# A change to a kernel

A Trainium2 kernel in raw Bass. Each change is traced through the code before it is run; then its result is given, and at the end why.

## The inputs

From the reference program:

~~~python
kernel_name = 'mk_macaron_d1_jaxref_r8_d97eaf'
_drawn_inputs = setup_inputs
def setup_inputs(seed: int=0):
    np.random.seed(seed)
    _w = jnp.asarray
    def _L0_attn_setup():
        import jax, jax.numpy as jnp
        import numpy as np
        HIDDEN = 128
        TILE = 128
        key = jax.random.key(seed)
        ks = jax.random.split(key, 9)
        B, S, D = (2, 512, HIDDEN)
        s = 1.0 / np.sqrt(D)
        return {'batch': jax.random.normal(ks[0], (B, S, D), jnp.float32), 'Wq': jax.random.normal(ks[1], (D, D), jnp.float32) * s, 'bq': jax.random.normal(ks[2], (D,), jnp.float32) * 0.01, 'Wk': jax.random.normal(ks[3], (D, D), jnp.float32) * s, 'bk': jax.random.normal(ks[4], (D,), jnp.float32) * 0.01, 'Wv': jax.random.normal(ks[5], (D, D), jnp.float32) * s, 'bv': jax.random.normal(ks[6], (D,), jnp.float32) * 0.01, 'Wo': jax.random.normal(ks[7], (D, D), jnp.float32) * s, 'bo': jax.random.normal(ks[8], (D,), jnp.float32) * 0.01}
    _L0_attn_in = _L0_attn_setup()
    def _L0_ffn_setup():
        import jax, jax.numpy as jnp
        import numpy as np
        TOP_K = 2
        E = 8
        D = 128
        F = 256
        B, S = (2, 128)
        key = jax.random.key(seed)
        ks = jax.random.split(key, 8)
        sc = 0.02
        return {'x_bsD': jax.random.normal(ks[0], (B, S, D), dtype=jnp.float32), 'router_DE': jax.random.normal(ks[1], (D, E), dtype=jnp.float32) * sc, 'w_in_shared_FD': jax.random.normal(ks[2], (F, D), dtype=jnp.float32) * sc, 'w_out_shared_DF': jax.random.normal(ks[3], (D, F), dtype=jnp.float32) * sc, 'w_swiglu_FD': jax.random.normal(ks[4], (F, D), dtype=jnp.float32) * sc, 'w_in_eDF': jax.random.normal(ks[5], (E, D, F), dtype=jnp.float32) * sc, 'w_swiglu_eDF': jax.random.normal(ks[6], (E, D, F), dtype=jnp.float32) * sc, 'w_out_eFD': jax.random.normal(ks[7], (E, F, D), dtype=jnp.float32) * sc}
    _L0_ffn_in = _L0_ffn_setup()
    _d = {'L0_attn_batch': _L0_attn_in['batch'], 'L0_attn_Wq': _L0_attn_in['Wq'], 'L0_attn_bq': _L0_attn_in['bq'], 'L0_attn_Wk': _L0_attn_in['Wk'], 'L0_attn_bk': _L0_attn_in['bk'], 'L0_attn_Wv': _L0_attn_in['Wv'], 'L0_attn_bv': _L0_attn_in['bv'], 'L0_attn_Wo': _L0_attn_in['Wo'], 'L0_attn_bo': _L0_attn_in['bo'], 'L0_ffn_router_DE': _L0_ffn_in['router_DE'], 'L0_ffn_w_in_shared_FD': _L0_ffn_in['w_in_shared_FD'], 'L0_ffn_w_out_shared_DF': _L0_ffn_in['w_out_shared_DF'], 'L0_ffn_w_swiglu_FD': _L0_ffn_in['w_swiglu_FD'], 'L0_ffn_w_in_eDF': _L0_ffn_in['w_in_eDF'], 'L0_ffn_w_swiglu_eDF': _L0_ffn_in['w_swiglu_eDF'], 'L0_ffn_w_out_eFD': _L0_ffn_in['w_out_eFD']}
    _x0 = _d['L0_attn_batch']
    _d['L0_attn_batch'] = jax.random.normal(jax.random.fold_in(jax.random.key(seed), 1), (16, 512, 128), dtype=_x0.dtype)
    del _x0
    return _d
def setup_inputs(seed=0):
    import zlib
    import numpy as np
    out = dict(_drawn_inputs(seed))
    spreads = {}
    factors = {'L0_attn_bq': 8.0,
     'L0_attn_bk': 8.0,
     'L0_attn_bv': 5.242,
     'L0_attn_bo': 5.433,
     'L0_ffn_router_DE': 8.0,
     'L0_ffn_w_in_shared_FD': 6.836,
     'L0_ffn_w_out_shared_DF': 6.76,
     'L0_ffn_w_swiglu_FD': 6.826,
     'L0_ffn_w_in_eDF': 8.0,
     'L0_ffn_w_swiglu_eDF': 8.0,
     'L0_ffn_w_out_eFD': 8.0}
    for name, (base, spread) in spreads.items():
        noise = np.random.default_rng([zlib.crc32(name.encode()), seed]).standard_normal(out[name].shape)
        drawn = base * np.exp(spread * noise) if base else spread * noise
        out[name] = jnp.asarray(drawn.astype(out[name].dtype))
    for name, factor in factors.items():
        out[name] = (out[name] * factor).astype(out[name].dtype)
    return out
~~~

## The kernel

This version passes the check below. Parts that the changes do not touch are left out, as marked.

~~~python
from contextlib import ExitStack
import concourse.bass as bass
from concourse import mybir
F32 = mybir.dt.float32
F32R = mybir.dt.float32r
BF16 = mybir.dt.bfloat16
I32 = mybir.dt.int32
U32 = mybir.dt.uint32
ACT = mybir.ActivationFunctionType
ALU = mybir.AluOpType
AXX = mybir.AxisListType.X
P = 128
BT = 4
# ... lines 14 to 16 left out
class Steps:
# ... lines 18 to 27 left out
    def mark(self):
        return self.last or (self.sem, self.base + self.n)
    def settle(self):
        self.eng.wait_ge(*self.mark())
    def enter(self, turn, per_turn):
        self.before = self.base + self.n
        self.base, self.n = self.before + turn * per_turn, 0
    def leave(self, turns, per_turn):
        assert self.n == per_turn, f"steps in a turn of the loop: {self.n}, not {per_turn}"
        self.base, self.n = self.before + turns * per_turn, 0
class At:
    def __init__(self, i, buf, uses, total):
        self.i, self.buf, self.uses = i, buf, uses
        self.live = not isinstance(i, int) or 0 <= i < total
def rolled(eng, total, ahead, behind, body, steps=None, per_turn=0, n=2, peel=2):
    first = -(-(behind + peel) // n) * n
    turns = (total - ahead - first) // n
    def peeled(i):
        body(lambda k: At(i + k, (i + k) % n, (i + k) // n, total))
    for i in range(-ahead, first):
        peeled(i)
    with eng.Fori(0, turns) as r:
        if steps:
            steps.enter(r, per_turn)
        for u in range(n):
            body(lambda k: At(first + r * n + (u + k), (first + u + k) % n, r + (first + u + k) // n, total))
        if steps:
            steps.leave(turns, per_turn)
    for i in range(first + turns * n, total + behind):
        peeled(i)
def due(count):
    return not isinstance(count, int) or count > 0
def macaron(nc, batch, wq, bq, wk, bk, wv, bv, wo, bo, router, w_in_sh, w_out_sh, w_sw_sh,
            w_in_e, w_sw_e, w_out_e, out):
    B, S, D = batch.shape
    E, _, F = w_in_e.shape
    N = B * S
    T = N // P
    NB = T // BT
    W = BT * P
    G = S // P
# ... lines 69 to 83 left out
    with ExitStack() as ctx:
# ... lines 85 to 90 left out
        bank = [ctx.enter_context(nc.psum_tensor(f"bank{i}", [P, 512], F32)) for i in range(8)]
# ... lines 92 to 98 left out
        SHH = sb("SHH", [P, 2 * F], F32R)
        SHL = sb("SHL", [P, 2 * F], F32R)
        WOS = sb("WOS", [P, FC, D])
        WT4 = sb("WT4", [P, 4, D])
        RT = sb("RT", [P, E])
        bq_s = sb("bq_s", [P, 1])
        bk_s = sb("bk_s", [P, 1])
        bias_row = sb("bias_row", [1, 2, D])
        one_row = sb("one_row", [1, P])
        ident = sb("ident", [P, P])
        before = sb("before", [P, P], BF16)
# ... lines 110 to 142 left out
        GATE = sb("GATE", [P, 2, BT, TOPK])
# ... lines 144 to 162 left out
        SHH_T = view(FC * W, FC, W)
# ... lines 164 to 166 left out
        KT = view(1536, W)
        PT = view(2048, 2, W)
        OT = view(3072, W)
# ... lines 170 to 173 left out
        H = sb("H", [P, 2, F])
        HT = sb("HT", [P, 2, F])
        Y2 = sb("Y2", [P, 2, TOPK, BT, D])
        big = sb("big", [P, 2, BT, W])
        V = sb("V", [P, 2, G, D])
# ... lines 179 to 181 left out
        R2 = sb("R2", [P, BT, G])
        R3 = sb("R3", [P, BT, 1])
        R4 = sb("R4", [P, BT, 1])
        vec = sem("vector_steps")
        act_s = sem("scalar_steps")
        pool_s = sem("pool_steps")
        k = dict((n, sem(n)) for n in (
            "weights_loaded small_loaded prep_transposed prep_read consts table_done pads_written "
            "stats_done std_done normed xt_turned xt_copied xt_split scored topped tanh_done picked ranked "
            "rank_read gate_done pay0 pay1 placed up0 up1 silu0 silu1 hid0 hid1 down shared_added "
            "xs_turned xs_high xs_low e_up e_silu e_hid e_turned e_copied e_down e_out "
            "a_stats a_std a_normed a_turned a_copied q_made k_made v_made q_ready k_ready v_ready "
            "s_made m_ready probs_ready scaled t_even t_odd c_even c_odd av_made ot_ready proj_made updated "
            "carried_s carried_y kept_split r_stats r_std combined stored_y summed").split())
# ... lines 196 to 208 left out
        def x_block(b):
            return X[:, ds(BT * b.i, BT), :] if not isinstance(b.i, int) else X[:, BT * b.i:BT * b.i + BT, :]
        def cut(buf, at, size):
            return buf[:, at:at + size] if isinstance(at, int) else buf[:, ds(at, size)]
        def cols(buf, b):
            return cut(buf, BT * b.i, BT)
        def tile_of(buf, t):
            return buf[:, t:t + 1, :] if isinstance(t, int) else buf[:, ds(t, 1), :]
        def chunk(ap, j):
            return ap[:, j * P:(j + 1) * P]
# ... lines 219 to 223 left out
        with nc.Block() as block:
# ... lines 225 to 237 left out
            def _(act):
# ... lines 239 to 247 left out
                act.dma_start(bk_s[:, :], bk.rearrange("(d a) -> d a", a=1)).then_inc(small, 16)
                act.dma_start(bias_row[:, 0, :], bv.rearrange("(a d) -> a d", a=1)).then_inc(small, 16)
                act.dma_start(bias_row[:, 1, :], bo.rearrange("(a d) -> a d", a=1)).then_inc(small, 16)
                act.wait_ge(small, 12 * 16)
                act.activation(bq_s[:, :], bq_s[:, :], ACT.Copy, scale=SCALE).then_inc(act_s, 1)
            @block.gpsimd
            def _(pool):
                st = Steps(pool, pool_s)
                for m, v in ((ident, 0.0), (before, 1.0), (ones, 1.0), (one_row, 1.0), (eps_c, EPS), (spare_p, 0.0), (pad_rows, 0.0),
# ... lines 257 to 270 left out
                st.settle()
                st.did(pool.tensor_copy(tile_no[:, :], tile_i[:, :]))
                st.did(pool.tensor_copy(expert_no[:, :], ints[:, E:2 * E]))
                pool.wait_ge(k["consts"], 1)
                st.settle()
                st.did(pool.iota(ints[:, 0:E], pattern=[[CAP, E]], base=0, channel_multiplier=0))
                st.settle()
                st.did(pool.tensor_copy(region[:, :], ints[:, 0:E]))
                st.did(pool.tensor_copy(next_row[:, :], ints[:, 0:E]))
                st.settle()
                st.did(pool.iota(ints[:, 0:1], pattern=[[0, 1]], base=0, channel_multiplier=1))
                st.settle()
                st.did(pool.tensor_copy(part_no[:, :], ints[:, 0:1]))
                st.settle()
                pool.wait_ge(k["pads_written"], 16)
                st.did(pool.iota(ints[:, 0:E], pattern=[[P, E]], base=PADS, channel_multiplier=1))
                st.settle()
                st.did(pool.tensor_copy(pad_rows[:, :, D:D + 1].bitcast(I32), ints[:, 0:E].unsqueeze(2)))
                st.settle()
            @block.tensor
            def _(pe):
                pe.wait_ge(k["small_loaded"], 12 * 16)
                pe.wait_ge(pool_s, 12)
                for c in range(4):
                    pe.transpose(chunk(bank[0], c), wst[:, c, :], ident[:, :])
                for n in range(4):
                    pe.transpose(chunk(bank[1], n), XN[:, 0, n, :], ident[:, :])
                for c in range(FC):
                    mm = pe.transpose(chunk(bank[2], c), wst[:, 4 + c, :], ident[:, :])
                mm.then_inc(k["prep_transposed"], 1)
            @block.vector
            def _(dve):
                st = Steps(dve, vec)
                dve.wait_ge(k["prep_transposed"], 1)
                st.did(dve.tensor_copy(SHT, bank[0][:, :]))
                st.did(dve.tensor_copy(WT4[:, :, :].rearrange("p n d -> p (n d)"), bank[1][:, :]))
                st.did(dve.tensor_copy(WOS[:, :, :].rearrange("p n d -> p (n d)"), bank[2][:, 0:F]))
                st.settle()
                st.did(dve.tensor_copy(SHH[:, :], SHT))
                dve.wait_ge(k["weights_loaded"], 48)
                st.did(dve.tensor_copy(WEH[:, :], stage))
                st.settle()
                st.did(dve.tensor_tensor(SHL[:, :], SHT, SHH[:, :].bitcast(F32), ALU.subtract))
                st.did(dve.tensor_tensor(WEL[:, :], stage, WEH[:, :].bitcast(F32), ALU.subtract))
                st.settle()
                vec_at.append(st.n)
        def xt_bank(done):
            return bank[3 if done else 0]
        def pe_route(pe, b, done):
            n = done + b.i
            pe.wait_ge(k["normed"], n + 1)
# ... lines 322 to 328 stand in the diff
        def pe_score(pe, b, done):
            n = done + b.i
            pe.wait_ge(k["xt_copied"], n + 1)
            if due(n):
                pe.wait_ge(k["rank_read"], n)
            for j in range(BT):
                mm = pe.matmul(bank[1][:, j * E:(j + 1) * E], XT32[:, b.buf, j * P:(j + 1) * P], RT[:, :],
                               start=True, stop=True)
            mm.then_inc(k["scored"], 1)
        def pe_rank(pe, b, done):
            pe.wait_ge(k["picked"], done + b.i + 1)
            rk = bank[1][:, 0:BT * E]
            hot = HOTB[:, :, :].rearrange("p j e -> p (j e)")
            pe.matmul(rk, before[:, :], hot, start=True, stop=False)
            for s in range(1, BT):
                pe.matmul(rk[:, s * E:], ones[:, :], hot[:, 0:(BT - s) * E], start=False, stop=(s == BT - 1))
            tot = bank[1][:, BT * E:(BT + 1) * E]
            for j in range(BT):
                mm = pe.matmul(tot, ones[:, :], hot[:, j * E:(j + 1) * E], start=(j == 0), stop=(j == BT - 1))
            mm.then_inc(k["ranked"], 1)
        def act_copy_xt(act, b, done):
            n = done + b.i
            act.wait_ge(k["xt_turned"], n + 1)
            if due(n - 1):
                act.wait_ge(k["scored"], n - 1)
            if due(n - 1):
                act.wait_ge(k["xt_split"], n - 1)
            act.activation(XT32[:, b.buf, :], xt_bank(done)[:, :], ACT.Copy).then_inc(k["xt_copied"], 1)
        def act_gates(act, b, done):
            n = done + b.i
            act.wait_ge(k["topped"], n + 1)
            if due(n - 1):
                act.wait_ge(k["gate_done"], n - 1)
            act.activation(TNH[:, b.buf, :, :], TOP[:, b.buf, :, 0:TOPK], ACT.Tanh, scale=0.5)\
               .then_inc(k["tanh_done"], 1)
        def act_payload(act, b, done):
            n = done + b.i
            act.wait_ge(k["gate_done"], n + 1)
            if due(BT * TOPK * 16 * (done // 2 + b.uses)):
                act.wait_ge(scattered[b.buf], BT * TOPK * 16 * (done // 2 + b.uses))
            for j in range(BT):
                ins = act.activation(PAY[:, b.buf, 1, j, 0:D], XN[:, b.buf, j, :], ACT.Copy,
                                     scale=GATE[:, b.buf, j, 1:2])
            ins.then_inc(k["pay1"], 1)
        def dve_norm(dve, st, b, done):
            n = done + b.i
            if due(n - 1):
                dve.wait_ge(k["xt_turned"], n - 1)
            if due(n - 1):
                dve.wait_ge(k["pay1"], n - 1)
            for j in range(BT):
                t = BT * b.i + j
                mean = cut(MEAN, t, 1) if done == 0 else MV[:, 1, j, 0:1]
                rstd = cut(RSTD, t, 1) if done == 0 else RST[:, 1, j:j + 1]
                ins = dve.tensor_scalar(XN[:, b.buf, j:j + 1, :], tile_of(X, t), mean, rstd, ALU.subtract, ALU.mult)
            st.signals(ins, k["normed"], n + 1)
        def dve_split(dve, st, b, done):
            dve.wait_ge(k["xt_copied"], done + b.i + 1)
# ... lines 387 to 421 left out
        def dve_payload(dve, st, b, done):
# ... lines 423 to 427 left out
            where = dest[:, :, BT * b.i:BT * b.i + BT] if isinstance(b.i, int) else dest[:, :, ds(BT * b.i, BT)]
# ... lines 429 to 455 left out
        def pe_shared_up(pe, b, done):
# ... lines 457 to 459 left out
            for c in range(FC):
                if due(n):
                    pe.wait_ge(k[f"hid{c}"], n)
                for g in range(2):
# ... lines 464 to 467 left out
                    mm = pe.matmul(ps[:, :], SHH[:, w], hi, start=False, stop=True)
                mm.then_inc(k[f"up{c}"], 1)
# ... lines 470 to 483 left out
        def pe_shared_down(pe, b, done):
# ... lines 485 to 489 left out
            for j in range(BT):
                for c in range(FC):
                    mm = pe.matmul(chunk(bank[6], j), SHH_T[:, c, j * P:(j + 1) * P], WOS[:, c, :],
                                   start=(c == 0), stop=(c == FC - 1))
            mm.then_inc(k["down"], 1)
# ... lines 495 to 499 left out
        with nc.Block() as block:
            @block.sync
            def _(sp):
                def load(at):
# ... lines 504 to 506 left out
                    sp.dma_start(x_block(b), x_t[:, BT * b.i:BT * b.i + BT, :] if isinstance(b.i, int)
                                 else x_t[:, ds(BT * b.i, BT), :]).then_inc(x_loaded[b.buf], 16)
                rolled(sp, NB, 0, 0, load)
            @block.vector
            def _(dve):
# ... lines 512 to 528 left out
                rolled(dve, NB, 0, 0, stats, st, 2 * (BT + 1))
# ... lines 530 to 532 left out
                def body(at):
                    new, b = at(1), at(0)
                    if new.live:
                        dve_norm(dve, st, new, 0)
# ... lines 537 to 546 left out
                rolled(dve, NB, 1, 0, body, st, 2 * (1 + 6 + 1 + 2))
                vec_at[0] = st.base + st.n
            @block.scalar
            def _(act):
                act.wait_ge(k["stats_done"], NB)
                act.activation(STD[:, :], VAR[:, :], ACT.Sqrt, bias=eps_c[:, :]).then_inc(k["std_done"], 1)
                def body(at):
# ... lines 554 to 561 left out
                rolled(act, NB, 1, 0, body)
            @block.tensor
            def _(pe):
                def body(at):
# ... lines 566 to 570 left out
                    if new.live:
                        pe_score(pe, new, 0)
# ... lines 573 to 576 left out
                rolled(pe, NB, 1, 0, body)
            @block.gpsimd
            def _(pool):
                rolled(pool, NB, 0, 0, lambda at: pool_scatter(pool, at(0), 0))
                for s in scattered:
                    pool.wait_ge(s, BT * TOPK * 16 * NB // 2)
        def experts(done):
            first = done == 0
            ffn = 0 if first else 1
            with nc.Block() as block:
                @block.vector
                def _(dve):
# ... lines 589 to 622 left out
                    def body(at):
# ... lines 624 to 642 left out
                    rolled(dve, NT, 2, 2, body, st, 0, n=SLOTS, peel=SLOTS)
                    vec_at[0] = st.base + st.n
                @block.gpsimd
                def _(pool):
# ... lines 647 to 657 left out
                    rolled(pool, NT, 0, 0, send, n=SLOTS)
# ... lines 659 to 676 left out
                def _(act):
                    def body(at):
# ... lines 679 to 685 left out
                        if ld.live:
# ... lines 687 to 689 left out
                            act.activation(HT[:, ld.buf % 2, :], bank[4 + ld.buf % 2][:, 0:F], ACT.Copy)\
                               .then_inc(k["e_copied"], 1)
                        if nx.live:
# ... lines 693 to 695 left out
                            act.activation(XSH[:, nx.buf % 2, :], bank[nx.buf % 2][:, 0:P], ACT.Copy)\
                               .then_inc(k["xs_high"], 1)
                    rolled(act, NT, 2, 1, body, n=SLOTS)
                @block.tensor
                def _(pe):
# ... lines 701 to 704 left out
                    def body(nx, t, ld, od, up_reg, down_reg):
# ... lines 706 to 716 left out
                        if od.live:
# ... lines 718 to 721 left out
                            for c in range(FC):
                                mm = pe.matmul(bank[6 + od.buf % 2][:, 0:D], HT[:, od.buf % 2, c * P:(c + 1) * P],
                                               WOE[:, ds(e * FC * D + c * D, D)], start=(c == 0), stop=(c == FC - 1))
                            mm.then_inc(k["e_down"], 1)
                        if ld.live:
# ... lines 727 to 729 left out
                            for c in range(FC):
                                mm = pe.transpose(chunk(bank[4 + ld.buf % 2], c), H[:, ld.buf % 2, c * P:(c + 1) * P],
                                                  ident[:, :])
                            mm.then_inc(k["e_turned"], 1)
# ... lines 734 to 739 left out
                    def some(lo, hi):
                        of = range(max(lo - 2, 0), min(hi, NT))
                        pe.reg_load(regs[:len(of)], expert_of[0:1, of[0]:of[-1] + 1])
                        for i in range(lo, hi):
                            def at(d):
                                return At(i + d, (i + d) % SLOTS, (i + d) // SLOTS, NT)
                            body(at(2), at(0), at(-1), at(-2), regs[of.index(i)] if i in of else None,
# ... lines 747 to 749 left out
                    with pe.Fori(0, turns) as r:
                        pe.reg_load(regs, expert_of[0:1, ds(r * SLOTS + 2, SLOTS + 2)])
                        for u in range(SLOTS):
                            def at(d):
                                return At(r * SLOTS + (4 + u + d), (4 + u + d) % SLOTS, r + (4 + u + d) // SLOTS, NT)
                            body(at(2), at(0), at(-1), at(-2), regs[u + 2], regs[u])
                    some(4 + turns * SLOTS, NT + 2)
        experts(0)
        def load_y(sp, b, done):
            if due(done + b.i - 1):
                sp.wait_ge(k["combined"], done + b.i - 1)
            src = results_t[:, :, BT * b.i:BT * b.i + BT, :] if isinstance(b.i, int) else results_t[:, :, ds(BT * b.i, BT), :]
            for c in range(TOPK):
                sp.dma_start(Y2[:, b.buf, c, :, :], src[:, c, :, :]).then_inc(y_loaded[b.buf], 8 * 2)
        def up_to(b, more):
            return b.i + more if not isinstance(b.i, int) else min(b.i + more, NB)
        with nc.Block() as block:
            @block.sync
            def _(sp):
                rolled(sp, NB, 0, 0, lambda at: load_y(sp, at(0), 0))
            @block.vector
            def _(dve):
                st = Steps(dve, vec, vec_at[0])
                def maximum(b, a):
                    dve.wait_ge(k["s_made"], BT * b.i + (a + 1))
                    if a == 0 and due(BT * b.i - BT):
                        dve.wait_ge(k["probs_ready"], BT * b.i - BT)
                    st.signals(dve.tensor_reduce(NM[:, b.buf, a, :],
                                                 bank[4 + a % 2][:, :].rearrange("p (g c) -> p g c", c=P),
                                                 AXX, ALU.max, negate=True), k["m_ready"], BT * b.i + (a + 1))
                def normalise(new):
                    if due(new.i):
                        dve.wait_ge(k["a_turned"], new.i)
                    for j in range(BT):
                        ins = dve.tensor_scalar(AN[:, j:j + 1, :], tile_of(X, BT * new.i + j),
                                                MV[:, 0, j, 0:1], RST[:, 0, j:j + 1],
                                                ALU.subtract, ALU.mult)
                    st.signals(ins, k["a_normed"], new.i + 1)
                def add_result(b):
                    dve.wait_ge(k["summed"], b.i + 1)
                    st.signals(dve.tensor_tensor(x_block(b), x_block(b), Y2[:, b.buf, 0, :, :], ALU.add),
                               k["combined"], b.i + 1)
                    return st.mark()
                def moments(b, which, after):
                    dve.wait_ge(*after)
                    carry(dve, 1 + which)
                    for j in range(BT):
                        st.did(dve.bn_stats(ST[:, which, j, :],
                                            tile_of(X, BT * b.i + j).rearrange("p a d -> p (a d)")))
                    return st.mark()
                def mean_var(b, which, after, done_sem):
                    dve.wait_ge(*after)
                    carry(dve, 3 + which)
                    for j in range(BT):
                        ins = dve.bn_aggr(MV[:, which, j, :], ST[:, which, j, :])
                    st.signals(ins, done_sem, b.i + 1)
                def update(c):
                    dve.wait_ge(k["proj_made"], c.i + 1)
                    st.signals(dve.tensor_tensor(x_block(c), bank[3][:, :].rearrange("p (j d) -> p j d", d=D),
                                                 x_block(c), ALU.add), k["updated"], c.i + 1)
                    return st.mark()
                def weight(b, n, after):
                    dve.wait_ge(*after)
                    sm = SUM[:, b.buf, :, :]
                    if n == 0:
                        ins = dve.reciprocal(R1[:, :, :], sm)
                    elif n == 1:
                        ins = dve.tensor_tensor(R2[:, :, :], R1[:, :, :], sm, ALU.mult)
                    elif n == 2:
                        ins = dve.tensor_reduce(R3[:, :, :], R2[:, :, :].unsqueeze(2), AXX, ALU.add)
                    elif n == 3:
                        ins = dve.tensor_scalar(R3[:, :, :], R3[:, :, :], 1e-6, None, ALU.add)
                    elif n == 4:
                        ins = dve.reciprocal(R4[:, :, :], R3[:, :, :])
                    else:
                        ins = dve.tensor_tensor(R2[:, :, :], R1[:, :, :], R4[:, :, :].to_broadcast([P, BT, G]),
                                                ALU.mult)
# ... lines 827 to 891 stand in the diff
                def exps(b, a):
                    act.wait_ge(k["m_ready"], BT * b.i + (a + 1))
                    if a == 0 and due(2 * (b.i - 1)):
                        act.wait_ge(k["t_odd"], 2 * (b.i - 1))
                    for g in range(G):
                        ins = act.activation(big[:, b.buf, a, g * P:(g + 1) * P], chunk(bank[4 + a % 2], g),
                                             ACT.Exp, bias=NM[:, b.buf, a, g:g + 1],
                                             accum_out=SUM[:, b.buf, a, g:g + 1])
                    ins.then_inc(k["probs_ready"], 1)
                def copy_turned(c, g):
                    h = g // 2
                    if g % 2 == 0:
                        act.wait_ge(k["t_even"], 2 * c.i + (h + 1))
                        if due(2 * (2 * c.i + h) - 1):
                            act.wait_ge(k["av_made"], 2 * (2 * c.i + h) - 1)
                        act.activation(PT[:, 0, :], bank[6][:, :], ACT.Copy).then_inc(k["c_even"], 1)
                    else:
                        act.wait_ge(k["t_odd"], 2 * c.i + (h + 1))
                        if due(2 * (2 * c.i + h)):
# ... lines 911 to 917 stand in the diff
                           .then_inc(k["a_std"], 1)
                    if old.live:
                        act.wait_ge(k["r_stats"], old.i + 1)
                        act.activation(SD[:, 1, :], MV[:, 1, :, 1], ACT.Sqrt, bias=eps_c[:, :])\
                           .then_inc(k["r_std"], 1)
                    if out.live:
                        act_gates(act, out, NB)
                    if b.live:
                        exps(b, 0)
                        exps(b, 1)
                    if c.live:
                        copy_turned(c, 0)
                    if b.live:
                        exps(b, 2)
                    if c.live:
                        copy_turned(c, 1)
                    if b.live:
                        exps(b, 3)
                    if c.live:
                        copy_turned(c, 2)
                    if new.live:
                        act.wait_ge(k["a_turned"], new.i + 1)
                        if due(new.i):
                            act.wait_ge(k["v_made"], new.i)
                        act.activation(AXT, bank[0][:, :], ACT.Copy).then_inc(k["a_copied"], 1)
                    if c.live:
                        copy_turned(c, 3)
                    if old.live:
                        act_copy_xt(act, old, NB)
                    if new.live:
                        act.wait_ge(k["q_made"], new.i + 1)
                        if due(BT * new.i):
# ... lines 950 to 974 stand in the diff
                    if a == 0:
                        pe.wait_ge(k["q_ready"], b.i + 1)
                        pe.wait_ge(k["k_ready"], b.i + 1)
                    if due(BT * b.i + (a - 1)):
                        pe.wait_ge(k["probs_ready"], BT * b.i + (a - 1))
                    pe.matmul(bank[4 + a % 2][:, :], QT[:, a * P:(a + 1) * P], KT,
                              start=True, stop=True).then_inc(k["s_made"], 1)
                def turn(c, g):
                    name = ("even", "odd")[g % 2]
                    if g == 0:
                        pe.wait_ge(k["scaled"], BT * (c.i + 1))
                    if due(2 * c.i + g // 2):
                        pe.wait_ge(k["c_" + name], 2 * c.i + g // 2)
                    for a in range(BT):
                        mm = pe.transpose(chunk(bank[6 + g % 2], a), big[:, c.buf, a, g * P:(g + 1) * P],
                                          ident[:, :])
                    mm.then_inc(k["t_" + name], 1)
                def times_values(c, g):
                    name = ("even", "odd")[g % 2]
                    if g == 0:
                        pe.wait_ge(k["v_ready"], c.i + 1)
                        if due(c.i):
                            pe.wait_ge(k["ot_ready"], c.i)
                    pe.wait_ge(k["c_" + name], 2 * c.i + (g // 2 + 1))
# ... lines 999 to 1015 stand in the diff
                    if new.live:
                        pe.wait_ge(k["a_normed"], new.i + 1)
                        if due(new.i):
                            pe.wait_ge(k["v_ready"], new.i)
# ... lines 1020 to 1030 stand in the diff
                    if new.live:
                        pe.wait_ge(k["a_copied"], new.i + 1)
                        if due(BT * new.i - 1):
# ... lines 1034 to 1066 stand in the diff
                                           Y2[:, ahead.buf, 1, :, :], ALU.add).then_inc(k["summed"], 1)
                    if out.live:
                        pool_scatter(pool, out, NB)
# ... lines 1070 to 1076 stand in the diff
        with nc.Block() as block:
            @block.sync
            def _(sp):
                rolled(sp, NB, 0, 0, lambda at: load_y(sp, at(0), NB))
            @block.tensor
            def _(pe):
                def body(at):
                    new, b = at(1), at(0)
                    if new.live:
                        pe_shared_up(pe, new, NB)
                    if b.live:
                        pe_shared_down(pe, b, NB)
                rolled(pe, NB, 1, 0, body)
            @block.scalar
            def _(act):
                def body(at):
                    new, b = at(1), at(0)
                    if new.live:
                        act_shared(act, new, NB)
                    if b.live:
                        act.wait_ge(k["combined"], NB + b.i + 1)
                        act.dma_start(out_t[:, BT * b.i:BT * b.i + BT, :] if isinstance(b.i, int)
                                      else out_t[:, ds(BT * b.i, BT), :], x_block(b)).then_inc(stored[b.buf], 16)
                        act.wait_ge(stored[b.buf], 16 * (b.uses + 1))
                rolled(act, NB, 1, 0, body)
            @block.vector
            def _(dve):
                st = Steps(dve, vec, vec_at[0])
                def body(at):
                    new, b, nxt = at(1), at(0), at(2)
                    if nxt.live:
                        dve_split_kept(dve, st, nxt)
                    if new.live:
                        dve_shared_mul(dve, st, new, NB)
                    if b.live:
                        dve_shared_add(dve, st, b, NB)
                        dve.wait_ge(y_loaded[b.buf], 32 * (NB // 2 + b.uses + 1))
                        st.settle()
                        st.did(dve.tensor_tensor(x_block(b), x_block(b), Y2[:, b.buf, 0, :, :], ALU.add))
                        st.settle()
                        st.signals(dve.tensor_tensor(x_block(b), x_block(b), Y2[:, b.buf, 1, :, :], ALU.add), k["combined"], NB + b.i + 1)
                rolled(dve, NB, 2, 0, body, st, 2 * 2)
_INS = ["L0_attn_batch", "L0_attn_Wq", "L0_attn_bq", "L0_attn_Wk", "L0_attn_bk", "L0_attn_Wv", "L0_attn_bv",
        "L0_attn_Wo", "L0_attn_bo", "L0_ffn_router_DE", "L0_ffn_w_in_shared_FD", "L0_ffn_w_out_shared_DF",
        "L0_ffn_w_swiglu_FD", "L0_ffn_w_in_eDF", "L0_ffn_w_swiglu_eDF", "L0_ffn_w_out_eFD"]
def kernel(**inputs):
    import numpy as np
    import concourse.bacc as bacc
    from concourse.bass_utils import run_bass_kernel_spmd as run
    nc = bacc.Bacc("TRN2", target_bir_lowering=False, num_devices=1)
    arrays, args = {}, []
# ... lines 1128 to 1136 left out
~~~

## The check

Each version is built for the chip and then run in the instruction-level simulator with its race detector on. The run must end, and the outputs must be finite and agree with the reference within bounds. A version can fail by a data race, a semaphore race, a deadlock, NaN or inf, wrong values, a read of memory that it has not written, or a refusal by the build. The simulator fills memory that was never written with NaN and refuses most reads of bytes that still belong to an earlier tile. The race detector takes semaphore waits and drains, with what follows from them, as order. Queue order serves between TensorE's matmuls and transposes, except in the row-tile case below; on another engine it does not order a compute instruction's write after an earlier compute instruction's read, whatever the distance. It also counts as data races, when nothing orders them, two engines on one PSUM bank and 32-partition quadrant, reads included; two matmuls from different row tiles of one tiling mode into one bank and quadrant; and two Pool instructions in which different Q7 cores both read or both write the same 16 partitions, the cores being counted from each operand's start partition. A wait on an engine's compute instruction covers its earlier compute instructions. Most reads of SBUF or PSUM bytes last written under another tensor's name are refused, padding included.

## Change 1, to the kernel above

~~~diff
--- before.py
+++ after.py
@@ -322,7 +322,7 @@
             if due(n):
                 pe.wait_ge(k["xt_copied"], n)
             if done:
-                pe.wait_ge(k["updated"], b.i + 1)
+                pe.wait_ge(k["updated"], b.i + 2 if not isinstance(b.i, int) else min(b.i + 2, NB))
             for j in range(BT):
                 mm = pe.transpose(chunk(xt_bank(done), j), XN[:, b.buf, j, :], ident[:, :])
             mm.then_inc(k["xt_turned"], 1)
@@ -827,65 +827,65 @@
                     st.did(ins)
                     return st.mark()
                 def scale(b, a):
-                    if a == 0:
-                        st.settle()
                     e3 = big[:, b.buf, a, :].rearrange("p (g c) -> p g c", c=P)
                     st.signals(dve.tensor_tensor(e3, e3, R2[:, a, :].unsqueeze(2).to_broadcast([P, G, P]),
                                                  ALU.mult), k["scaled"], BT * b.i + (a + 1))
                 def body(at):
-                    ahead, new, b, c, old, out = at(2), at(1), at(0), at(-1), at(-2), at(-3)
+                    ahead, new, b, c, upd, old, out = (at(d) for d in range(2, -5, -1))
                     if b.live:
                         maximum(b, 0)
                         maximum(b, 1)
                     if new.live:
                         dve.wait_ge(k["a_std"], new.i + 1)
                         st.did(dve.reciprocal(RST[:, 0, :], SD[:, 0, :]))
+                        rst_new = st.mark()
                     if old.live:
                         dve.wait_ge(k["r_std"], old.i + 1)
                         st.did(dve.reciprocal(RST[:, 1, :], SD[:, 1, :]))
-                    st.settle()
-                    if new.live:
+                        rst_old = st.mark()
+                    if c.live:
+                        st.settle()
+                        for a in range(BT):
+                            scale(c, a)
+                    if b.live:
+                        maximum(b, 2)
+                    if new.live:
+                        dve.wait_ge(*rst_new)
                         normalise(new)
-                    if b.live:
-                        maximum(b, 2)
+                    if upd.live:
+                        updated = update(upd)
+                    if b.live:
+                        maximum(b, 3)
+                    if old.live:
+                        dve.wait_ge(*rst_old)
+                        dve_norm(dve, st, old, NB)
                     if out.live:
                         dve_payload(dve, st, out, NB)
-                    if b.live:
-                        maximum(b, 3)
-                    if out.live:
                         dve_place(dve, st, out, NB)
-                    if old.live:
-                        dve_norm(dve, st, old, NB)
                     if ahead.live:
                         added = add_result(ahead)
                     if b.live:
                         r1 = weight(b, 0, (k["probs_ready"], BT * (b.i + 1)))
+                    if upd.live:
+                        seen_u = moments(upd, 1, updated)
+                    if b.live:
+                        r2 = weight(b, 1, r1)
                     if ahead.live:
                         seen = moments(ahead, 0, added)
                     if b.live:
-                        r2 = weight(b, 1, r1)
-                    if c.live:
-                        updated = update(c)
-                    if b.live:
                         r3 = weight(b, 2, r2)
+                    if upd.live:
+                        mean_var(upd, 1, seen_u, k["r_stats"])
+                    if b.live:
+                        r3 = weight(b, 3, r3)
                     if ahead.live:
                         mean_var(ahead, 0, seen, k["a_stats"])
                     if b.live:
-                        r3 = weight(b, 3, r3)
-                    if c.live:
-                        seen = moments(c, 1, updated)
-                    if b.live:
                         r4 = weight(b, 4, r3)
-                    if c.live:
-                        mean_var(c, 1, seen, k["r_stats"])
-                    if b.live:
                         weight(b, 5, r4)
                     if old.live:
                         dve_top(dve, st, old, NB)
-                    if b.live:
-                        for a in range(BT):
-                            scale(b, a)
-                rolled(dve, NB, 2, 3, body, st, 2 * 25)
+                rolled(dve, NB, 2, 4, body, st, 2 * 25)
                 vec_at[0] = st.base + st.n
             @block.scalar
             def _(act):
@@ -911,7 +911,7 @@
                             act.wait_ge(k["av_made"], 2 * (2 * c.i + h))
                         act.activation(PT[:, 1, :], bank[7][:, :], ACT.Copy).then_inc(k["c_odd"], 1)
                 def body(at):
-                    new, b, c, old, out = at(1), at(0), at(-1), at(-2), at(-3)
+                    new, b, c, old, out = at(1), at(0), at(-1), at(-3), at(-4)
                     if new.live:
                         act.wait_ge(k["a_stats"], new.i + 1)
                         act.activation(SD[:, 0, :], MV[:, 0, :, 1], ACT.Sqrt, bias=eps_c[:, :])\
@@ -950,25 +950,23 @@
                             act.wait_ge(k["s_made"], BT * new.i)
                         act.activation(QT, bank[4][:, :], ACT.Identity, bias=bq_s[:, :], scale=SCALE)\
                            .then_inc(k["q_ready"], 1)
+                        act.wait_ge(k["k_made"], new.i + 1)
+                        if due(BT * new.i):
+                            act.wait_ge(k["s_made"], BT * new.i)
+                        act.activation(KT, bank[5][:, :], ACT.Identity, bias=bk_s[:, :]).then_inc(k["k_ready"], 1)
+                        act.wait_ge(k["v_made"], new.i + 1)
+                        if due(4 * (new.i - 1)):
+                            act.wait_ge(k["av_made"], 4 * (new.i - 1))
+                        act.activation(V[:, new.buf, :, :].rearrange("p g d -> p (g d)"), bank[0][:, :], ACT.Copy)\
+                           .then_inc(k["v_ready"], 1)
                     if c.live:
                         act.wait_ge(k["av_made"], 4 * (c.i + 1))
                         if due(c.i):
                             act.wait_ge(k["proj_made"], c.i)
                         act.activation(OT, bank[2][:, :], ACT.Copy).then_inc(k["ot_ready"], 1)
-                    if new.live:
-                        act.wait_ge(k["k_made"], new.i + 1)
-                        if due(BT * new.i):
-                            act.wait_ge(k["s_made"], BT * new.i)
-                        act.activation(KT, bank[5][:, :], ACT.Identity, bias=bk_s[:, :]).then_inc(k["k_ready"], 1)
                     if out.live:
                         act_payload(act, out, NB)
-                    if new.live:
-                        act.wait_ge(k["v_made"], new.i + 1)
-                        if due(4 * (new.i - 1)):
-                            act.wait_ge(k["av_made"], 4 * (new.i - 1))
-                        act.activation(V[:, new.buf, :, :].rearrange("p g d -> p (g d)"), bank[0][:, :], ACT.Copy)\
-                           .then_inc(k["v_ready"], 1)
-                rolled(act, NB, 1, 3, body)
+                rolled(act, NB, 1, 4, body)
             @block.tensor
             def _(pe):
                 def score(b, a):
@@ -999,17 +997,18 @@
                     pe.matmul(bank[2][:, :], V[:, c.buf, g, :], PT[:, g % 2, :], start=(g == 0),
                               stop=(g == G - 1)).then_inc(k["av_made"], 1)
                 def body(at):
-                    new, b, c, old, out = at(1), at(0), at(-1), at(-2), at(-3)
+                    new, b, c, old, out = at(1), at(0), at(-1), at(-3), at(-4)
                     if b.live:
                         score(b, 0)
                         score(b, 1)
+                        score(b, 2)
                     if c.live:
                         turn(c, 0)
                         turn(c, 1)
+                    if b.live:
+                        score(b, 3)
                     if out.live:
                         pe_rank(pe, out, NB)
-                    if b.live:
-                        score(b, 2)
                     if c.live:
                         times_values(c, 0)
                         turn(c, 2)
@@ -1020,11 +1019,10 @@
                         for j in range(BT):
                             mm = pe.transpose(chunk(bank[0], j), AN[:, j, :], ident[:, :])
                         mm.then_inc(k["a_turned"], 1)
-                    if b.live:
-                        score(b, 3)
                     if c.live:
                         times_values(c, 1)
                         turn(c, 3)
+                    if c.live:
                         times_values(c, 2)
                     if old.live:
                         pe_route(pe, old, NB)
@@ -1034,33 +1032,31 @@
                             pe.wait_ge(k["probs_ready"], BT * new.i - 1)
                         pe.matmul(bank[4][:, :], WT4[:, 0, :], AXT, start=True, stop=True)\
                           .then_inc(k["q_made"], 1)
-                    if c.live:
-                        times_values(c, 3)
-                    if new.live:
                         if due(BT * new.i):
                             pe.wait_ge(k["probs_ready"], BT * new.i)
                         pe.matmul(bank[5][:, :], WT4[:, 1, :], AXT, start=True, stop=True)\
                           .then_inc(k["k_made"], 1)
-                    if c.live:
-                        pe.wait_ge(k["ot_ready"], c.i + 1)
-                        pe.wait_ge(k["xt_copied"], NB + c.i)
-                        for j in range(BT):
-                            pe.matmul(chunk(bank[3], j), OT[:, j * P:(j + 1) * P], WT4[:, 3, :], start=True, stop=False)
-                            mm = pe.matmul(chunk(bank[3], j), one_row[:, :], bias_row[:, 1, :], start=False, stop=True)
-                        mm.then_inc(k["proj_made"], 1)
-                    if old.live:
-                        pe_score(pe, old, NB)
-                    if new.live:
                         for j in range(BT):
                             pe.matmul(chunk(bank[0], j), AXT[:, j * P:(j + 1) * P], WT4[:, 2, :],
                                       start=True, stop=False)
                             mm = pe.matmul(chunk(bank[0], j), one_row[:, :], bias_row[:, 0, :], start=False, stop=True)
                         mm.then_inc(k["v_made"], 1)
-                rolled(pe, NB, 1, 3, body)
+                    if c.live:
+                        times_values(c, 3)
+                    if old.live:
+                        pe_score(pe, old, NB)
+                    if c.live:
+                        pe.wait_ge(k["ot_ready"], c.i + 1)
+                        pe.wait_ge(k["xt_copied"], NB + c.i - 1 if not isinstance(c.i, int) else NB + max(c.i - 1, 0))
+                        for j in range(BT):
+                            pe.matmul(chunk(bank[3], j), OT[:, j * P:(j + 1) * P], WT4[:, 3, :], start=True, stop=False)
+                            mm = pe.matmul(chunk(bank[3], j), one_row[:, :], bias_row[:, 1, :], start=False, stop=True)
+                        mm.then_inc(k["proj_made"], 1)
+                rolled(pe, NB, 1, 4, body)
             @block.gpsimd
             def _(pool):
                 def body(at):
-                    ahead, old, out = at(2), at(-2), at(-3)
+                    ahead, old, out = at(2), at(-3), at(-4)
                     if ahead.live:
                         pool.wait_ge(y_loaded[ahead.buf], 32 * (ahead.uses + 1))
                         pool.tensor_tensor(Y2[:, ahead.buf, 0, :, :], Y2[:, ahead.buf, 0, :, :],
@@ -1070,7 +1066,7 @@
                     if old.live:
                         pool.wait_ge(k["xt_copied"], NB + old.i + 1)
                         pool.tensor_copy(cut(XTR, W * old.i, W), XT32[:, old.buf, :]).then_inc(k["xt_split"], 1)
-                rolled(pool, NB, 2, 3, body)
+                rolled(pool, NB, 2, 4, body)
                 for s in scattered:
                     pool.wait_ge(s, BT * TOPK * 16 * NB)
         experts(NT)
~~~

### Trace

1. The hunks, in order.
- `pe_route`: the `updated` wait rises from `b.i + 1` to `b.i + 2`, capped at NB (bank 3).
- Vector body: `old` and `out` move to -3 and -4, and a new `upd` at -2 does `update`, `moments` and `mean_var`. `scale` moves to the next trip on `c`. One `st.settle()` becomes conditional and the one inside `scale` goes. Touched: R1 to R4, RST, MV, ST, big, XN, X. `behind` becomes 4.
- Scalar body: offsets; KT and V copies come before OT.
- Tensor body: offsets; `score(b, 2)` and `score(b, 3)` come earlier; K and V products precede `times_values(c, 3)`; the projection comes last with `xt_copied` at `NB + c.i - 1`.
- Pool body: offsets, `behind` 4.

2. Trip counts. B*S = 8192, T = 64, NB = 16. On the vector queue `first` = ceil(6/2)*2 = 6 and turns = (16-2-6)//2 = 4, so the loop covers 6 to 13 and peeled trips are -2 to 5 and 14 to 19. With behind 3, `first` was also 6. Inside the loop every stage is live (`out` is at least 2, `ahead` at most 15). The set of `did` calls per trip is unchanged (2 reciprocals, 8 statistics, 6 weights, and the helpers), so `2 * 25` holds.

3. Does `scale(c, a)` read the right R2? R2 has one copy. In trip i, `weight(i, 5)` writes it; in trip i+1, `st.settle()` under `c.live` follows a reciprocal `did`, whose wait covers `weight(i, 5)`. Even at i = 16, where `new` is dead, `old` = 13 supplies that reciprocal. `weight(b, 1)` then overwrites R2 after waiting on `r1`, the mark of `weight(b, 0)`, issued after all four scales. R1, R3 and R4 get the same cover. This closes.

4. Buffer `big`. `exps(b, 0)` waits `t_odd` for `2*(b.i-1)`: all turns of b-2, done in trip b-1. Scales of c use the other half. `turn(c, 0)` waits `scaled` at 4*(c+1), now signalled in the same trip. SUM is reused two batches later, behind that same chain through `scaled`. Closed.

5. Statistics. `mean_var(upd)` in trip i-1 raises `r_stats` to i-2; in trip i, `old` = i-3 waits for exactly i-2. `dve_norm(old)` reads MV[:,1] before `mean_var(upd)` overwrites it, and the latter waits `seen_u`, issued after `dve_norm`. RST[:,1] is rewritten the next trip: with b live the `r1` wait covers the reader, and at 16 and 17 `seen_u` does. After 18 nothing rewrites it. For slot 0, `rst_new` orders the reciprocal before `normalise`, and `added` or `seen` cover the overwrite. At trip 17 the `st.settle()` under `c.live` does not run, but `moments` waits on `update`, issued after the earlier `mean_var`, so ST[:,1] is safe.

6. Bank 3, steady state. In trip i: `update(i-2)` reads it, `pe_route(i-3)` writes it, the scalar copy reads it, and the projection of i-1 writes it. The route waits `updated` >= i-1, which is `update(i-2)`. The projection waits `xt_copied` >= NB+i-2, which is the copy of i-3. Trips 16, 17 and 18 give `updated` 15, 16 and min(17,16) = 16. Fine.

7. Bank 3, start. At i = 2, `old` = -1 is dead, so no route waits for `updated`, yet projection 1 writes the bank that `update(0)` reads. Its own waits are `ot_ready` 2 and `xt_copied` 16. Is the update ordered? On the tensor queue, the K product for `new` = 3 comes earlier and waits `probs_ready` >= 12. That needs `exps(2, 3)`, which waits `m_ready` 12 from `maximum(2, 3)`, issued after `update(0)` on the vector queue. A wait on it covers the update. At i = 1 nothing from this block has used the bank. The suspected bank conflict closes through that chain.

8. Other banks. Q into bank 4 waits `probs_ready` 4*new-1, K into bank 5 waits 4*new, and the next `score(b, 0)` waits `q_ready` and `k_ready`. V into bank 0 follows `a_copied`, and the next transposes wait `v_ready`. For V in SBUF, the copy waits `av_made` 4*(new.i-1) = 4*(c.i+1), so every value product of c is past. `score(b, 2)` waits `probs_ready` 4b+1, which frees bank 4, and `score(b, 3)` waits 4b+2, which frees bank 5. Bank 2 is guarded by `ot_ready`.

9. Does any queue wait in a circle? Tensor at `score(b, 2)` needs `exps(b, 0)`, whose inputs come from `maximum(b, 0)` and the previous trip. `turn(c, 0)` needs `scaled`, which needs the two square roots; those stand first on the scalar queue. `maximum(b, 3)` follows `update(upd)`, whose projection was in the previous trip. The route needs that update, which needs nothing later from tensor. V on the scalar queue needs `times_values(c, 3)`, which needs only `copy_turned(c, 3)`, earlier on that queue. `pe_score(old)` needs `rank_read` from `dve_place(out)`, reached after `maximum(b, 3)`; `pe_rank` is already issued. The projection needs OT, after V. Pool waits on the payload at the scalar trip's end, while scalar needs `xt_split` and `scattered` from two batches back. No cycle appears.

10. XN. `dve_norm(old)` waits `pay1` n-1, the payload of the batch two back, finished in trip i-1, and `xt_turned` n-1. `dve_payload(out)` uses the other half. Adjacent stages still differ by one batch.

11. `dve_norm` now precedes `dve_place`. Trip 18 has `dve_place(14)` then `dve_top(15)` with no other printed wait between, and `scored` covers only up to `rank_read`. Could `dve_top` overwrite something still read? Both helper bodies are left out. The helpers likely wait internally. It remains a small unknown.

12. Weighing. Every printed overwrite and read meets a wait, counts agree, no new tensor or operand kind appears, and no cycle is found. The riskiest access is projection 1 into bank 3 against `update(0)`, closed by `pe.wait_ge(k["probs_ready"], BT * new.i)`. The forecast is a pass, with a residual chance of a data race in the hidden helpers.

Verdict before the run: it passes the check (chance of passing: 83 in 100).

### Result

The version passed the check.

## Why change 1 passed

A near version failed with a data race:

~~~text
RaceCondition: Single-core race (core 0)
READ(R2) without proper synchronization with prior op WRITE(R2) which is DVE instruction #1189, but this READ is only synchronized with DVE instructions through #1188.
Prior Instruction I-3230 : DVE TensorTensor wait:S[vector_steps]>=282 out=[dt.float32@R2_set:[[16, 128], [1, 16]]] in=[dt.float32@R1_set:[[16, 128], [1, 16]], dt.float32@R4_set:[[4, 128], [1, 4], [0, 4]]] op=AluOpType.mult  update:S[vector_steps]++1
Current Instruction I-3237 : DVE TensorTensor out=[dt.float32@big_set:[[4096, 128], [1, 512]]] in=[dt.float32@big_set:[[4096, 128], [1, 512]], dt.float32@R2_set:[[16, 128], [1, 4], [0, 128]]] op=AluOpType.mult  update:S[scaled]++1
~~~

From that version to this one (the hunks that bear on the fault; 7 others are left out):

~~~diff
--- before.py
+++ after.py
@@ -845,4 +845,5 @@
                         rst_old = st.mark()
                     if c.live:
+                        st.settle()
                         for a in range(BT):
                             scale(c, a)
~~~

The tightest spot is R2, which has one copy and now lives across a trip boundary. In one trip `weight(b, 5, r4)` writes it. In the next, `scale(c, a)` reads it for the same batch.

The line that keeps this right is `st.settle()` under `if c.live:`, before the four scales. By then at least one reciprocal has been recorded: for `new` in trips 1 to 14, for `old` in trips 15 and 16. A wait on it covers the earlier R2 write.

The near version lacked that line. Its message names the write, a multiply of R1 by broadcast R4, which is `weight(b, 5)`. It also names the read, a multiply of `big` by R2, which is `scale`. The reader was synchronized only through #1188, and the write is #1189. The `s_made` and square-root waits in between do not depend on that write.

The deciding rule comes from the checker and the message: DVE queue order is not synchronization. The VectorE page also asks for a semaphore on a same-engine read-after-write, though it measured one intervening op as enough to remove the stale read. What the near version would do on a chip is not run.

The next use is safe too: `weight(b, 1, r1)` waits for an instruction issued after all four scales.

The trace in hindsight. The forecast was right. Step 3 decided it: it found the R2 carry and closed it with `st.settle()`, the line the near version lacked. Step 12 ranked bank 3 as riskiest, while the near run failed on R2. Step 7's bank 3 chain recounts correctly: `new` = 3 waits `probs_ready` 12, which needs `maximum(2, 3)`, issued after `update(0)`. Loop counts 6 and 4, and `updated` values 15, 16, 16, also hold. Step 11 rested on the left-out bodies of `dve_top` and `dve_place` and guessed that they wait internally. The pass settles that doubt for the checker only. Step 3 also leans on the part of `Steps` that is left out.

To carry over. When software pipelining moves a DVE reader of a single-copy buffer into the next trip, check that a wait reaching the last write stands before the first read, and that the next overwrite waits past the last read, in the drain trips as well.
